# A change to a kernel

A Trainium2 kernel in Tile for eight cores. Each change is traced through the code before it is run; then its result is given, and at the end why.

## The inputs

From the reference program:

~~~python
kernel_name = 'mk_xattn_ffn_d2_seqx_r8_2553f0'
~~~

The reference program's inputs, by name, type and shape, before any split over the cores:

~~~text
x: bfloat16 [16, 64, 256]
ctx_512: bfloat16 [16, 64, 64]
L0_ffn_router_w: bfloat16 [8, 256]
L0_ffn_gate_w: bfloat16 [8, 512, 256]
L0_ffn_up_w: bfloat16 [8, 512, 256]
L0_ffn_down_w: bfloat16 [8, 256, 512]
L1_xattn_Wq: bfloat16 [2048, 256]
L1_xattn_w_kc_q: bfloat16 [16, 128, 192]
L1_xattn_w_kc_kv: bfloat16 [16, 128, 64]
L1_xattn_W_qr: bfloat16 [16, 192, 64]
L1_xattn_W_kr: bfloat16 [16, 64, 64]
L1_xattn_Wo: bfloat16 [256, 2048]
L1_ffn_weight: bfloat16 [256, 256]
L1_ffn_scale: bfloat16 [256]
L1_ffn_expert_masks: bfloat16 [32, 256, 256]
L1_ffn_router_w: bfloat16 [32, 256]
~~~

## The kernel

This version passes the check below. Parts that the changes do not touch are left out, as marked.

~~~python
import numpy as np
from concourse import mybir
F = mybir.dt.float32
B = mybir.dt.bfloat16
H = mybir.dt.float16
ALU = mybir.AluOpType
ACT = mybir.ActivationFunctionType
AX = mybir.AxisListType
EPS = 1e-5
RND = 1536.0
I16 = mybir.dt.int16
C8 = ("core_a", "core_b", "hbm")
GROUPS = [list(range(8))]
def input_shard_spec():
    return {
        "x": (C8, None, None),
        "ctx_512": (C8, None, None),
        "L0_ffn_gate_w": (C8, None, None),
        "L0_ffn_up_w": (C8, None, None),
        "L0_ffn_down_w": (C8, None, None),
        "L1_xattn_Wq": (C8, None),
        "L1_xattn_w_kc_q": (C8, None, None),
        "L1_xattn_w_kc_kv": (C8, None, None),
        "L1_xattn_W_qr": (C8, None, None),
        "L1_xattn_W_kr": (C8, None, None),
        "L1_xattn_Wo": (None, C8),
        "L1_ffn_expert_masks": (C8, None, None),
    }
def _tables():
    ident = np.eye(128, dtype=np.float16)
    sel = np.zeros((128, 2, 2, 2, 64), np.float16)
    for kk in range(4):
        for half in range(2):
            for g in range(4):
                sel[32 * kk + kk * 8 + half * 4 + g, half, g // 2, g % 2, :] = 1
    s32 = np.arange(64, dtype=np.float32)
    def rope(dim):
        inv = (1.0 / 10000.0 ** (np.arange(0, dim, 2, dtype=np.float32) / dim)).astype(np.float32)
        f = s32[:, None] * inv[None, :]
        return np.repeat(np.sin(f), 2, axis=-1), np.repeat(np.cos(f), 2, axis=-1)
    sq, cq = rope(192)
    sk, ck = rope(64)
    c2 = np.zeros((128, 128), np.float16)
    c2[0:64, 0:64] = ck
    c2[64:128, 0:64] = ck
    sk2 = sk.copy()
    sk2[:, :32] *= -1
    c2[0:64, 64:128] = sk2
    c2[64:128, 64:128] = sk2
    rq = np.zeros((96, 2, 2, 2, 2, 64), np.float16)
    rq[:, 0, :, 0] = cq[:, :96].T[:, None, None, :]
    rq[:, 0, :, 1] = cq[:, 96:].T[:, None, None, :]
    rq[:, 1, :, 0] = sq[:, 96:].T[:, None, None, :]
    rq[:, 1, :, 1] = -sq[:, :96].T[:, None, None, :]
    cen = np.full((128, 2, 257), -1.0 / 256.0, np.float16)
    for c in range(2):
        cen[np.arange(128), c, c * 128 + np.arange(128)] += 1
    cen[:, :, 256] = 1.0 / 256.0
    return ident, sel.reshape(128, 512), c2, rq.reshape(96, 1024), cen.reshape(128, 514)
def kernel(tc, ins, outs):
    nc = tc.nc
    with nc.allow_low_precision(reason="fp16/bf16 operands"):
        with tc.sbuf_pool(name="sb", bufs=1) as p, tc.sbuf_pool(name="wk", bufs=3) as wk, \
                tc.psum_pool(name="pa", bufs=4) as pa, tc.psum_pool(name="pb", bufs=3) as pb, \
                tc.psum_pool(name="ph", bufs=1) as ph:
            ET = mybir.EngineType
            with tc.manual_schedule(engines={ET.PE, ET.DVE, ET.Activation, ET.Pool, ET.SP}):
                _emit(tc, ins, outs, p, wk, pa, pb, ph)
SCHEDULE = """
wpos/V/- rwp/PE/A trp/PE/A xcp/PE/A rwpx/S/- pos/V/- wneg/V/- wop1/PE/A xcpx/S/- neg/V/- trpx/V/- wop0/PE/B
ap1/PE/B trq/PE/B lgp/PE/A wop0x/S/- kvp/PE/A dp0/PE/B ap0/PE/A trqx/S/- gate0/PE/B lgpx/V/- up0/PE/A wop1x/S/-
mx8/V/- gate1/PE/A ap1x/S/- up1/PE/B nv1/V/- ga/V/- e8/S/- dT0/V/- rl0/S/- cw/V/- ap0x/V/- r20/S/- gate2/PE/B
rcs/V/- rl1/S/- ua/V/- comb/V/- diag0/G/- r21/S/- act0/V/- vp/PE/A up2/PE/B mm0/V/- rl2/S/- act1/V/- gate3/PE/A
vpx/S/- r22/S/- rl3/S/- vv0/V/- mp/PE/A mm1/V/- up3/PE/B ys0/G/- gate4/PE/A r23/S/- rv0/V/- act2/V/- vv1/V/-
rl4/S/- mpx/S/- tm0/G/- up4/PE/B mm2/V/- dp3/PE/A r24/S/- act3/V/- gate5/PE/B rl5/S/- rv1/V/- diag2/G/- tm1/G/-
vv2/V/- T0/PE/A mm3/V/- dT3/S/- rv2/V/- qt0/V/- up5/PE/A ys1/G/- vv3/V/- dp1/PE/B dp2/PE/B gate6/PE/A T1/PE/A
tm2/G/- act4/V/- r25/S/- dT2/S/- wsend/G/- rv3/V/- dT1/S/- up6/PE/B act5/V/- mm4/V/- gate7/PE/B ys2/G/- mm5/V/-
rl6/S/- r26/S/- qt1/V/- D0/PE/B tm3/G/- vv4/V/- vv5/V/- rl7/S/- T2/PE/A diag3/G/- act6/V/- y0/S/- D1/PE/A rv4/V/-
qt2/V/- mm6/V/- T3/PE/A ys3/G/- qt3/V/- rv5/V/- vv6/V/- kvT/S/- tm4/G/- up7/PE/B r27/S/- D2/PE/B act7/V/- T4/PE/A
rv6/V/- D3/PE/B y1/S/- tm5/G/- qt4/V/- mm7/V/- r1p/PE/A T5/PE/A ys4/G/- vv7/V/- tm6/G/- qt5/V/- D4/PE/A y4/S/-
T6/PE/B D5/PE/A rv7/V/- tm7/V/- T7/PE/A qt6/V/- qt7/V/- diag1/G/- ys6/G/- D6/PE/A y3/S/- y2/S/- y6/S/- D7/PE/B
K00/PE/B K21/PE/B K41/PE/A ys5/G/- wtp/PE/A ys7/G/- y5/V/- KM00/V/- K61/PE/A K01/PE/B KM41/V/- mk1/PE/A y7/S/-
KM01/S/- K40/PE/B wts/V/- KM61/S/- wm1/V/- mk0/PE/A x2send/G/- K60/PE/B heat_a/PE/- x2p/PE/A heat_b/PE/- KM60/V/-
KM40/S/- wm0/V/- mk3/PE/A h2t/V/- hp/PE/B heat_c/PE/- sq2/S/- K20/PE/B rw1T/S/- hT/V/- wm3/V/- Q5/PE/A Q4/PE/A
Q2/PE/B qb5/S/- Q6/PE/A KM21/V/- KM20/S/- qb4/V/- qc5/V/- qc4/V/- Q7/PE/B qs4/V/- Q3/PE/A rs2/G/- qb2/S/- qs5/G/-
qb6/S/- qc2/V/- S4/PE/B qs6/G/- we0/G/- qb7/S/- qs2/V/- Q1/PE/A qc6/V/- S5/PE/- qb3/S/- qc7/V/- qb1/S/- Q0/PE/B
mean2/V/- S6/PE/A qs7/V/- nx2/V/- S2/PE/B qc3/V/- qs3/G/- qc1/V/- qb0/S/- nx3/V/- NX2/PE/- qc0/V/- qs0/V/-
S3/PE/- NX3/PE/- nx1/V/- exp2/S/- S7/PE/A sm2/V/- nx4/V/- S0/PE/A rsm2/V/- qs1/G/- En2/G/- exp3/S/- sm3/V/-
S1/PE/- nx0/V/- rsm3/V/- NX1/PE/- En3/G/- NX4/PE/- exp1/S/- exp4/S/- sm1/V/- NX0/PE/- rsm1/V/- sm4/V/- exp0/S/-
wfs0/G/- ep2/PE/B ep3/PE/B En1/G/- ET2/S/- ET3/S/- cp3/PE/A sm0/V/- cp2/PE/B rsm4/V/- rsm0/V/- En0/V/- ep1/PE/A
mk2/PE/A ep0/PE/B we1/G/- cT3/S/- En4/V/- ET1/V/- ET0/V/- ao3/PE/- cT2/S/- ep4/PE/B cp1/PE/A ET4/V/- cp0/PE/B
cp4/PE/A xc2/V/- xc2u/G/- ao2/PE/- cT1/S/- wm2/V/- ao1/PE/- cT0/S/- ao0/PE/- cT4/S/- ao4/PE/- wfs1/G/-
"""
class _Ops:
    def __init__(self):
        self.ops = {}
    def add(self, name, eng, fn, deps=(), reads=(), alloc=(), rel=0.0, boost=0.0):
        assert name not in self.ops
        self.ops[name] = fn
    def issue(self, engines, bank):
        for item in SCHEDULE.split():
            name, e, b = item.split("/")
            bank[0] = b
            self.ops.pop(name)(engines[e])
        assert not self.ops
def _emit(tc, ins, outs, p, wk, pa, pb, ph):
    nc = tc.nc
    V, S, G, T = nc.vector, nc.scalar, nc.gpsimd, nc.tensor
    out = outs[0]
    id_np, sel_np, c2_np, rq_np, cen_np = _tables()
    id_d = nc.inline_tensor(id_np, name="tab_id")
    sel_d = nc.inline_tensor(sel_np, name="tab_sel")
    c2_d = nc.inline_tensor(c2_np, name="tab_k")
    cen_d = nc.inline_tensor(cen_np, name="tab_cen")
    rq_d = nc.inline_tensor(rq_np, name="tab_q")
    cnt = [0]
    def sb(shape, dt, name):
        cnt[0] += 1
        return p.tile(shape, dt, name=name, tag=f"{name}_{cnt[0]}")
    def w(shape, dt, name, tag=None):
        return wk.tile(shape, dt, name=name, tag=tag or name)
    def psA(shape, dt, name):
        return pa.tile(shape, dt, name=name, tag="A")
    def psB(shape, dt, name):
        return pb.tile(shape, dt, name=name, tag="B")
    def exchange(dst, stream):
        return tc.collective(replica_groups=GROUPS, shared_outs=[dst], sems=1, stream=stream)
    def send(cc, dst, src, kw=dict(repeat="R p f -> S p R f")):
        cc.remote_dma_broadcast_einops(dst, src, remote_sem=cc.sems[0], **kw)
        cc.wait_inc(cc.sems[0], 16, acquire=[dst])
    D = nc.sync.dma_start
    x = sb([128, 256], B, "x")
    D(out=x[:], in_=ins["x"][:].rearrange("b s d -> (b s) d"))
    ctx = sb([128, 2, 64], B, "ctx")
    cin = ins["ctx_512"][:].rearrange("b s d -> s b d")
    S.dma_start(out=ctx[0:64], in_=cin)
    identt = sb([128, 128], H, "ident")
    D(out=identt[:], in_=id_d[:])
    ident = identt[:]
    S.dma_start(out=ctx[64:128], in_=cin)
    wraw = {}
    for nm in ("gate", "up"):
        t = sb([128, 4, 256], B, nm + "_raw")
        D(out=t[:], in_=ins[f"L0_ffn_{nm}_w"][0].rearrange("(c p) d -> p c d", p=128))
        wraw[nm] = t
    sel = sb([128, 512], H, "sel")
    D(out=sel[:], in_=sel_d[:])
    wqr = sb([96, 2, 2, 64], B, "wqr")
    for half in range(2):
        D(out=wqr[:, half], in_=ins["L1_xattn_W_qr"][:, half * 96:(half + 1) * 96, :].rearrange("h q r -> q h r"))
    t = sb([128, 2, 512], B, "down_raw")
    D(out=t[:], in_=ins["L0_ffn_down_w"][0].rearrange("(c p) d -> p c d", p=128))
    wraw["down"] = t
    wkr = sb([64, 2, 64], B, "wkr")
    D(out=wkr[:], in_=ins["L1_xattn_W_kr"][:].rearrange("h d r -> d h r"))
    wq = sb([128, 2, 256], B, "wq")
    D(out=wq[:], in_=ins["L1_xattn_Wq"][:].rearrange("(h k) d -> k h d", k=128))
    kcq = sb([128, 2, 192], B, "kcq")
    D(out=kcq[:], in_=ins["L1_xattn_w_kc_q"][:].rearrange("h k q -> k h q"))
    kckv = sb([128, 2, 64], B, "kckv")
    D(out=kckv[:], in_=ins["L1_xattn_w_kc_kv"][:].rearrange("h k d -> k h d"))
    wo = sb([128, 2, 256], B, "wo")
# ... lines 163 to 181 left out
    hot = ph.tile([128, 512], F, name="hot", tag="hot")
    def heat(n, t=hot):
        for _ in range(n):
            T.matmul(t[:], lhsT=hz[:, 0:128], rhs=hz[:], start=True, stop=True)
# ... lines 186 to 189 left out
    V.memset(ones[:], 1.0)
    nm = sb([128, 32], H, "nm")
    V.memset(nm[:], 0.0)
    ctxz = sb([64, 2, 2, 4, 4, 4, 8], H, "ctxz")
    V.memset(ctxz[:], 0.0)
    VB = sb([128, 2, 8, 2, 9], H, "VB")
# ... lines 196 to 202 left out
    NW = 1218
    wsend = sb([128, NW], H, "wsend")
    wall_ = sb([128, 8, NW], H, "wall_")
    cc1 = exchange(rcv[:], "x1")
# ... lines 207 to 217 left out
    KB = sb([128, 2, 2, 4, 64], H, "KB")
# ... lines 219 to 252 left out
    def abs_sum(i, nmw):
        junk = w([128, 1024], B, "junk", "act")
        S.activation(junk[:], wraw[nmw][:].rearrange("p a c -> p (a c)"), ACT.Abs, accum_out=cols[:, i:i + 1])
# ... lines 256 to 270 left out
    def mean_abs(c0, c1_):
        totp = psB([128, 3], F, "totp")
        T.matmul(totp[:, c0:c1_], lhsT=ones[:], rhs=cols[:, c0:c1_], start=True, stop=True)
        return totp
    def thresholds(totp, c0, c1_):
        V.tensor_scalar(bw[:, c0:c1_], totp[:, c0:c1_], 1.0 / 131072.0, EPS, ALU.mult, ALU.max)
        V.tensor_scalar(th[:, c0:c1_], bw[:, c0:c1_], 0.5, None, ALU.mult)
        V.tensor_scalar(nth[:, c0:c1_], bw[:, c0:c1_], -0.5, None, ALU.mult)
    for pr in range(2):
        for kk in (2 * pr, 2 * pr + 1):
            V.tensor_reduce(nm[:, kk * 8:kk * 8 + 8], Sb[kk][:].rearrange("p h g t -> p (h g) t"), axis=AX.X, op=ALU.max, negate=True)
        nm4 = sb([128, 4, 32], H, "nm4")
        V.tensor_copy(nm4[:], nm[:].unsqueeze(1).to_broadcast([128, 4, 32]))
        if pr == 1:
            totp = mean_abs(0, 3)
# ... lines 286 to 303 left out
    def compare(i, nmw):
        raw = wraw[nmw][:].rearrange("p a c -> p (a c)")
        pos = w([128, 1024], B, "pos", "rl")
        neg = w([128, 1024], B, "neg", "r2")
        V.tensor_scalar(pos[:], raw, th[:, i:i + 1], None, ALU.is_gt)
        V.tensor_scalar(neg[:], raw, nth[:, i:i + 1], None, ALU.is_lt)
        tern[nmw] = (pos, neg)
    wT = {}
    def transpose_weight(nmw):
        wt = sb([128, 1024], B, nmw + "T")
        pos, neg = tern[nmw]
        for j in range(2):
            wp = psB([128, 512], F, "wp")
            for c in range(4):
                o = c * 256 + j * 128
                T.matmul(wp[:, c * 128:(c + 1) * 128], lhsT=pos[:, o:o + 128], rhs=identb[:], start=True, stop=False)
                T.matmul(wp[:, c * 128:(c + 1) * 128], lhsT=neg[:, o:o + 128], rhs=nident[:], start=False, stop=True)
            S.copy(wt[:, j * 512:(j + 1) * 512], wp[:])
        wT[nmw] = wt
    def transpose_down():
        wt = sb([128, 4, 258], H, "downT")
        pos, neg = tern["down"]
        for ic in range(4):
            wp = psB([128, 257], F, "wp")
            for hc in range(2):
                o = hc * 512 + ic * 128
                T.matmul(wp[:], lhsT=pos[:, o:o + 128], rhs=cen[:, hc], start=hc == 0, stop=False)
                T.matmul(wp[:], lhsT=neg[:, o:o + 128], rhs=ncen[:, hc], start=False, stop=hc == 1)
            S.copy(wt[:, ic, 0:257], wp[:])
        wT["down"] = wt
# ... lines 334 to 355 left out
    def centre(a, b_, name):
        xs = sb([128, 256], F, name)
        sm_ = sb([128, 1], F, name + "sm")
        V.tensor_tensor_reduce(out=xs[:], in0=a, in1=b_, scale=1.0, scalar=0.0, op0=ALU.add, op1=ALU.add, accum_out=sm_[:])
        nmn = sb([128, 1], F, name + "nm")
        V.tensor_scalar(nmn[:], sm_[:], -1.0 / 256.0, None, ALU.mult)
        return xs, nmn
    def rstd(xc_, name, up=1.0):
        ssq = sb([128, 1], F, name + "sq")
        jk = w([128, 256], F, "sqj", "qb")
        S.activation(jk[:], xc_, ACT.Square, accum_out=ssq[:])
        ve = sb([128, 1], F, name + "ve")
        rs = sb([128, 1], F, name + "rs")
        def finish():
            G.tensor_scalar(ve[:], ssq[:], 1.0 / 256.0, EPS / (up * up), ALU.mult, ALU.add)
            G.tensor_tensor(rs[:], ve[:], nhalf[:], ALU.pow)
        return rs, finish
# ... lines 373 to 381 left out
    UP = 64.0
# ... lines 383 to 401 left out
    G.memset(y[:, :, 257:258], 0.0)
    G.memset(wsend[:, 1217:1218], 0.0)
    rcf = rcv[:, :, 256:258].bitcast(F).rearrange("p r o -> p (r o)")
    ga = sb([128, 8], F, "ga")
    ua = sb([128, 8], F, "ua")
    wqrT = sb([128, 192], B, "wqrT")
    wkrT = sb([128, 64], B, "wkrT")
# ... lines 409 to 411 left out
    lg = sb([128, 8], F, "lg")
    mx8 = sb([128, 8], F, "mx8")
    nv1 = sb([128, 1], F, "nv1")
    e8 = sb([128, 8], F, "e8")
    cw = sb([128, 8], F, "cw")
    cs = sb([128, 1], F, "cs")
    rcs = sb([128, 1], F, "rcs")
    comb = sb([128, 8], F, "comb")
    diag = sb([128, 8, 128], H, "diag")
    def Aall(c, r, lo, n):
        return wall_[:, r, c * 384 + lo:c * 384 + lo + n]
    P = _Ops()
    cls = [None]
    f = {}
    X1_AT = 3.1
    def op(name, eng, deps=(), reads=(), alloc=(), rel=0.0, boost=0.0):
        def reg(fn):
            P.add(name, eng, fn, deps, reads, alloc, rel, boost)
            return fn
        return reg
    def copy(e, o_, i_):
        (S.copy if e is S else V.tensor_copy)(o_, i_)
    def psP(shape, dt, name):
        return (psA if cls[0] == "A" else psB)(shape, dt, name)
    def pair(name, pe, ev, mk, out_, view=lambda t: t, deps=()):
        def go(e):
            f[name] = mk()
        P.add(name, {"PE": pe}, go, deps=deps, alloc=["P"])
        P.add(name + "x", ev, lambda e: copy(e, out_, view(f[name])), reads=[name])
    def mk_trp():
        t = psP([128, 2, 96], B, "trp")
        for half in range(2):
            T.transpose(t[:, half], wqr[:, half].rearrange("q h r -> q (h r)"), identb[0:96, 0:96])
        return t
    def mk_trp2():
        t = psP([128, 64], B, "trp2")
        T.transpose(t[:], wkr[:].rearrange("d h r -> d (h r)"), identb[0:64, 0:64])
        return t
    def mk_xcp():
        t = psP([128, 2, 128], F, "xcp")
        for half in range(2):
            T.transpose(t[:, half], xc[:, half * 128:(half + 1) * 128], identf[:])
        return t
    def mk_rwp():
        t = psP([128, 2, 8], B, "rwp")
        for half in range(2):
            T.transpose(t[:, half], rw0[:, half * 128:(half + 1) * 128], identb[0:8, 0:8])
        return t
    pair("trp", .12, {"V": .17, "S": .2}, mk_trp, wqrT[:], lambda t: t[:].rearrange("p a c -> p (a c)"))
    pair("trq", .04, {"V": .1, "S": .13}, mk_trp2, wkrT[:], lambda t: t[:])
    pair("xcp", .3, {"V": .33, "S": .26}, mk_xcp, xcT[:], lambda t: t[:])
    pair("rwp", .1, {"V": .08, "S": .13}, mk_rwp, rw0T[:], lambda t: t[:])
    for h in range(2):
        def mk_wop(h=h):
            t = psP([128, 257], F, "wop")
            for c in range(2):
                T.matmul(t[:], lhsT=wo[:, c, h * 128:(h + 1) * 128], rhs=cen[:, c], start=c == 0, stop=c == 1)
            return t
        pair(f"wop{h}", .26, {"S": .27, "V": .33}, mk_wop, woT[:, h, 0:257], lambda t: t[:])
    def mk_lgp():
        t = psP([128, 8], F, "lgp")
        for half in range(2):
            T.matmul(t[:], lhsT=xcT[:, half], rhs=rw0T[:, half], start=half == 0, stop=half == 1)
        return t
    pair("lgp", .3, {"V": .07, "S": .13}, mk_lgp, lg[:], lambda t: t[:], deps=["xcpx", "rwpx"])
    for c in range(2):
        def mk_ap(c=c):
            t = psP([128, 384], F, "ap")
            for h in range(2):
                T.matmul(t[:, h * 192:(h + 1) * 192], lhsT=wq[:, h, c * 128:(c + 1) * 128], rhs=kcq[:, h], start=True, stop=True)
            return t
        pair(f"ap{c}", .2, {"S": .37, "V": .46}, mk_ap, wsend[:, c * 384:(c + 1) * 384], lambda t: t[:])
    def mk_mp():
        t = psP([128, 192], F, "mp")
        for h in range(2):
            T.matmul(t[64 * h:64 * h + 64], lhsT=wkrT[64 * h:64 * h + 64], rhs=wqrT[64 * h:64 * h + 64], start=True, stop=True, tile_position=(64 * h, 64 * h))
        return t
    pair("mp", .1, {"V": .27, "S": .21}, mk_mp, wsend[:, 768:960], lambda t: t[:], deps=["trpx", "trqx"])
    def mk_vp():
        t = psP([128, 257], F, "vp")
        for h in range(2):
            T.matmul(t[64 * h:64 * h + 64], lhsT=kckv[:, h], rhs=woT[:, h, 0:257], start=True, stop=True, tile_position=(0, 64 * h))
        return t
    pair("vp", .22, {"V": .33, "S": .27}, mk_vp, wsend[:, 960:1217], lambda t: t[:], deps=["wop0x", "wop1x"])
    @op("ga", {"V": .13}, rel=X1_AT)
    def _(e):
        V.tensor_scalar(ga[:], rcf, bw[:, 0:1], None, ALU.mult)
    @op("ua", {"V": .13}, rel=X1_AT)
    def _(e):
        V.tensor_scalar(ua[:], rcf, bu127[:], None, ALU.mult)
    @op("mx8", {"V": .08}, deps=["lgpx"])
    def _(e):
        V.max(mx8[:], lg[:])
    @op("nv1", {"V": .07}, deps=["mx8"])
    def _(e):
        V.scalar_tensor_tensor(nv1[:], mx8[:, 0:1], -1.0, rs1[:], ALU.mult, ALU.mult)
    def combine_diag(q):
        G.tensor_tensor(diag[:, 2 * q:2 * q + 2], ident.unsqueeze(1).to_broadcast([128, 2, 128]),
                        comb[:, 2 * q:2 * q + 2].unsqueeze(2).to_broadcast([128, 2, 128]), ALU.mult)
    def ffn_ops(r):
        def first(nm):
            def go(e):
                t = f[nm, r] = psP([128, 512], F, nm)
                for half in range(2):
                    T.matmul(t[:], lhsT=rcv[:, r, half * 128:(half + 1) * 128].bitcast(B), rhs=wT[nm][:, half * 512:(half + 1) * 512], start=half == 0, stop=half == 1)
            return go
        P.add(f"gate{r}", {"PE": .53}, first("gate"), rel=X1_AT, deps=[f"up{r - 1}"] if r else [], alloc=["P"])
        P.add(f"up{r}", {"PE": .53}, first("up"), deps=[f"gate{r}"], alloc=["P"])
        @op(f"rl{r}", {"S": .57}, deps=["ga"], reads=[f"gate{r}"], alloc=["rl"])
        def _(e):
            f["rl", r] = w([128, 512], F, "rl")
            S.activation(f["rl", r][:], f["gate", r][:], ACT.Relu, scale=ga[:, r:r + 1])
        @op(f"r2{r}", {"S": .52}, reads=[f"rl{r}"], alloc=["r2"])
        def _(e):
            f["r2", r] = w([128, 512], F, "r2")
            S.activation(f["r2", r][:], f["rl", r][:], ACT.Square)
        @op(f"act{r}", {"V": .66}, deps=["ua"], reads=[f"up{r}", f"r2{r}"], alloc=["act"])
        def _(e):
            f["act", r] = w([128, 512], F, "act")
            V.scalar_tensor_tensor(f["act", r][:], f["up", r][:], ua[:, r:r + 1], f["r2", r][:], ALU.mult, ALU.mult)
        @op(f"mm{r}", {"V": .6}, reads=[f"act{r}"], alloc=["mm"])
        def _(e):
            f["mm", r] = w([128, 1], F, "mm")
            V.tensor_reduce(f["mm", r][:], f["act", r][:], axis=AX.X, op=ALU.max, apply_absolute_value=True)
        @op(f"vv{r}", {"V": .07}, reads=[f"mm{r}"], alloc=["vv"])
        def _(e):
            f["vv", r] = w([128, 1], F, "vv")
            V.tensor_scalar(f["vv", r][:], f["mm", r][:], 1.0 / 127.0, EPS, ALU.mult, ALU.max)
        @op(f"rv{r}", {"V": .07}, reads=[f"vv{r}"], alloc=["rv"])
        def _(e):
            f["rv", r] = w([128, 1], F, "rv")
            V.reciprocal(f["rv", r][:], f["vv", r][:])
        @op(f"tm{r}", {"V": .4, "G": .66}, reads=[f"act{r}", f"rv{r}"], alloc=["tm"])
        def _(e):
            f["tm", r] = w([128, 512], H, "tm")
            e.tensor_scalar(f["tm", r][:], f["act", r][:], f["rv", r][:], RND, ALU.mult, ALU.add)
        @op(f"ys{r}", {"G": .14}, reads=[f"vv{r}"], alloc=["ys"])
        def _(e):
            f["ys", r] = w([128, 1], F, "ys")
            G.tensor_tensor(f["ys", r][:], f["vv", r][:], bd127[:], ALU.mult)
        @op(f"T{r}", {"PE": .26}, deps=[f"D{r - 2}"] if r >= 2 else [], reads=[f"tm{r}"], alloc=["P"])
        def _(e):
            f["qtp", r] = psP([128, 512], H, "qtp")
            for ic in range(4):
                T.transpose(f["qtp", r][:, ic * 128:(ic + 1) * 128], f["tm", r][:, ic * 128:(ic + 1) * 128], ident)
        @op(f"qt{r}", {"V": .33}, reads=[f"T{r}"], alloc=["qt"])
        def _(e):
            f["qt", r] = w([128, 512], B, "qt")
            V.tensor_scalar(f["qt", r][:], f["qtp", r][:], RND, 127.0, ALU.subtract, ALU.min)
        @op(f"D{r}", {"PE": .53}, deps=[f"dT{i}" for i in range(4)], reads=[f"qt{r}"], alloc=["P"])
        def _(e):
            f["yp", r] = psP([128, 257], F, "yp")
            for ic in range(4):
                T.matmul(f["yp", r][:], lhsT=f["qt", r][:, ic * 128:(ic + 1) * 128], rhs=wT["down"][:, ic, 0:257], start=ic == 0, stop=ic == 3)
        @op(f"y{r}", {"S": .36, "V": .36}, reads=[f"D{r}", f"ys{r}"], boost=(7 - r) * 2.0)
        def _(e):
            if e is S:
                S.activation(y[:, r, 0:257], f["yp", r][:], ACT.Copy, scale=f["ys", r][:])
            else:
                V.tensor_scalar(y[:, r, 0:257], f["yp", r][:], f["ys", r][:], None, ALU.mult)
    @op("wsend", {"G": .3}, deps=["ap0x", "ap1x", "mpx", "vpx"], rel=2.5)
    def _(e):
        send(cc, wall_[:], wsend[:])
        ccw.__exit__(None, None, None)
        f["cc2"] = exchange(yr[:], "x2")
        f["c2"] = f["cc2"].__enter__()
    dt_ = sb([128, 4, 258], H, "downT")
    wT["down"] = dt_
    for nm, tag, o_ in (("pos", "rl", ALU.is_gt), ("neg", "r2", ALU.is_lt)):
        def go(e, nm=nm, tag=tag, o_=o_):
            f[nm] = w([128, 1024], B, nm, tag)
            V.tensor_scalar(f[nm][:], wraw["down"][:].rearrange("p a c -> p (a c)"), (th if nm == "pos" else nth)[:, 2:3], None, o_)
        P.add(nm, {"V": .4}, go, alloc=[tag])
    for ic in range(4):
        def go(e, ic=ic):
            f["dp", ic] = wp = psP([128, 257], F, "wp")
            for hc in range(2):
                o = hc * 512 + ic * 128
                T.matmul(wp[:], lhsT=f["pos"][:, o:o + 128], rhs=cen[:, hc], start=hc == 0, stop=False)
                T.matmul(wp[:], lhsT=f["neg"][:, o:o + 128], rhs=ncen[:, hc], start=False, stop=hc == 1)
        P.add(f"dp{ic}", {"PE": .53}, go, reads=["pos", "neg"], alloc=["P"])
        def go(e, ic=ic):
            copy(e, dt_[:, ic, 0:257], f["dp", ic][:])
        P.add(f"dT{ic}", {"S": .27, "V": .33}, go, reads=[f"dp{ic}"])
    @op("e8", {"S": .29}, deps=["nv1"])
    def _(e):
        S.activation(e8[:], lg[:], ACT.Exp, bias=nv1[:], scale=rs1[:])
    @op("cw", {"V": .14}, deps=["e8"])
    def _(e):
        V.scalar_tensor_tensor(cw[:], lg[:], mx8[:, 1:2], e8[:], ALU.is_ge, ALU.mult, accum_out=cs[:])
    @op("rcs", {"V": .07}, deps=["cw"])
    def _(e):
        V.reciprocal(rcs[:], cs[:])
    @op("comb", {"V": .13}, deps=["rcs"])
    def _(e):
        V.tensor_scalar(comb[:], cw[:], rcs[:], None, ALU.mult)
    for q in range(4):
        P.add(f"diag{q}", {"G": .57}, lambda e, q=q: combine_diag(q), deps=["comb"])
    kvT = sb([128, 128], H, "kvT")
    KM = sb([96, 2, 8, 2, 128], H, "KM")
    @op("kvp", {"PE": .17}, alloc=["P"])
    def _(e):
        f["kvp"] = kvp = psP([128, 128], F, "kvp")
        for b in range(2):
            for d in range(2):
                T.matmul(kvp[64 * d:64 * d + 64, 64 * b:64 * b + 64], lhsT=kvr[64 * d:64 * d + 64, b], rhs=ident[64 * d:64 * d + 64, 64 * d:64 * d + 64], start=True, stop=True, tile_position=(64 * d, 64 * d))
    @op("kvT", {"S": .16}, reads=["kvp"])
    def _(e):
        S.copy(kvT[:], f["kvp"][:])
    for r in range(0, 8, 2):
        for h in range(2):
            def go(e, r=r, h=h):
                f["kmp", r, h] = t = psP([96, 2, 2, 128], F, "kmp")
                for rr in range(2):
                    for half in range(2):
                        T.matmul(t[:, rr, half], lhsT=wall_[64 * h:64 * h + 64, r + rr, 768 + half * 96:768 + (half + 1) * 96], rhs=kvT[64 * h:64 * h + 64], start=True, stop=True, tile_position=(64 * h, 0))
            P.add(f"K{r}{h}", {"PE": .27}, go, deps=["kvT", ("wsend", 6.9)], alloc=["P"])
            def go(e, r=r, h=h):
                copy(e, KM[:, h, r:r + 2], f["kmp", r, h][:])
            P.add(f"KM{r}{h}", {"S": .48, "V": .6}, go, reads=[f"K{r}{h}"])
    wpos = sb([128, 512], B, "wpos")
    wneg = sb([128, 512], B, "wneg")
    fwf = fw[:].rearrange("p c i -> p (c i)")
    P.add("wpos", {"V": .2}, lambda e: V.tensor_scalar(wpos[:], fwf, 0.25, None, ALU.is_gt))
    P.add("wneg", {"V": .2}, lambda e: V.tensor_scalar(wneg[:], fwf, -0.25, None, ALU.is_lt))
    wts = sb([128, 2, 256], B, "wts")
    Wall = [sb([128, 8, 1024], B, f"Wall{e}") for e in range(2)]
    wms = [sb([128, 1024], B, f"wm{e}") for e in range(2)]
    @op("wtp", {"PE": .53}, deps=["wpos", "wneg"], alloc=["P"])
    def _(e):
        f["wtp"] = wtp = psP([128, 2, 256], F, "wtp")
        for ic in range(2):
            for oc in range(2):
                o = oc * 256 + ic * 128
                T.matmul(wtp[:, ic, oc * 128:(oc + 1) * 128], lhsT=wpos[:, o:o + 128], rhs=identb[:], start=True, stop=False)
                T.matmul(wtp[:, ic, oc * 128:(oc + 1) * 128], lhsT=wneg[:, o:o + 128], rhs=nident[:], start=False, stop=True)
    @op("wts", {"V": .6}, reads=["wtp"])
    def _(e):
        V.tensor_tensor(wts[:], f["wtp"][:], fsc[:].unsqueeze(1).to_broadcast([128, 2, 256]), ALU.mult)
    for m in range(4):
        def go(e, m=m):
            f["mk", m] = t = psP([128, 2, 256], B, "mkp")
            for ic in range(2):
                for oc in range(2):
                    T.transpose(t[:, ic, oc * 128:(oc + 1) * 128], msk[:, m, oc, ic * 128:(ic + 1) * 128], identb[:])
        P.add(f"mk{m}", {"PE": .27}, go, deps=["wtp"], alloc=["P"])
        def go(e, m=m):
            V.tensor_tensor(wms[m // 2][:, (m % 2) * 512:(m % 2 + 1) * 512], f["mk", m][:].rearrange("p a c -> p (a c)"), wts[:].rearrange("p a c -> p (a c)"), ALU.mult)
        P.add(f"wm{m}", {"V": .34}, go, deps=["wts"], reads=[f"mk{m}"])
    for r in range(8):
        ffn_ops(r)
    @op("x2send", {"G": .1}, deps=[f"y{r}" for r in range(8)] + [f"diag{q}" for q in range(4)])
    def _(e):
        send(f["c2"], yr[:], y[:], dict(rearrange="R p S f -> S p R f"))
        f["cc2"].__exit__(None, None, None)
    for i in range(2):
        def go(e, i=i):
            f["wf", i] = exchange(Wall[i][:], f"wf{i}")
            f["wfc", i] = f["wf", i].__enter__()
        P.add(f"we{i}", {"G": .05}, go, deps=["x2send" if i == 0 else "wfs0"], rel=33.0 * i)
        def go(e, i=i):
            send(f["wfc", i], Wall[i][:], wms[i][:])
            f["wf", i].__exit__(None, None, None)
        P.add(f"wfs{i}", {"G": .3}, go, deps=[(f"we{i}", 2.4), f"wm{2 * i}", f"wm{2 * i + 1}"], rel=39.0 * i, boost=6.0 - 4 * i)
    h2t = sb([128, 256], H, "h2t")
    hT = sb([128, 2, 128], H, "hT")
    xc2 = sb([128, 256], F, "xc2")
    mean2 = sb([128, 1], F, "mean2")
    xc2u = sb([128, 256], F, "xc2u")
    GR = [(0, 1), (2, 3), (4, 5), (6,), (7,)]
    @op("x2p", {"PE": 1.0}, deps=[("x2send", 2.25)], alloc=["P"])
    def _(e):
        f["x2p"] = psP([128, 257], F, "x2p")
        for i in range(8):
            T.matmul(f["x2p"][:], lhsT=diag[:, i], rhs=yr[:, i, 0:257], start=i == 0, stop=i == 7)
    @op("h2t", {"V": .34}, reads=["x2p"])
    def _(e):
        V.scalar_tensor_tensor(h2t[:], f["x2p"][:, 0:256], 1.0 / UP, xcs[:], ALU.mult, ALU.add)
    @op("sq2", {"S": .4}, deps=["h2t"], alloc=["qb"])
    def _(e):
        f["rs2"], f["fin2"] = rstd(h2t[:], "l2", UP)
    @op("rs2", {"G": .7}, reads=["sq2"], boost=3.0)
    def _(e):
        f["fin2"]()
    @op("hp", {"PE": .13}, deps=["h2t"], alloc=["P"])
    def _(e):
        f["hp"] = psP([128, 2, 128], H, "hp")
        for half in range(2):
            T.transpose(f["hp"][:, half], h2t[:, half * 128:(half + 1) * 128], ident)
    @op("hT", {"V": .2}, reads=["hp"])
    def _(e):
        V.tensor_copy(hT[:], f["hp"][:])
    @op("xc2", {"V": .34}, reads=["x2p"], boost=6.0)
    def _(e):
        V.scalar_tensor_tensor(xc2[:], f["x2p"][:, 0:256], 1.0 / UP, xcs[:], ALU.mult, ALU.add)
    @op("mean2", {"V": .07}, reads=["x2p"], boost=6.0)
    def _(e):
        V.tensor_tensor(mean2[:], f["x2p"][:, 256:257], nmean[:], ALU.subtract)
    @op("xc2u", {"G": .36}, deps=["xc2"])
    def _(e):
        G.tensor_scalar(xc2u[:], xc2[:], UP, 0.0, ALU.mult, ALU.add)
    aop = hot[:, 0:257]
    n_ao = [0]
    n_q = [0, 0]
    for nm_, n_h in (('a', 4), ('b', 1), ('c', 1)):
        P.add('heat_' + nm_, {}, lambda e, n_h=n_h: heat(n_h))
    def query_ops(r):
        @op(f"Q{r}", {"PE": .53}, deps=["hT"], alloc=["P"])
        def _(e):
            f["Q", r] = t = psP([96, 2, 2, 128], F, "qbp")
            for h in range(2):
                for half in range(2):
                    for c in range(2):
                        T.matmul(t[:, h, half], lhsT=Aall(c, r, h * 192 + half * 96, 96), rhs=hT[:, c], start=c == 0, stop=c == 1)
        @op(f"qb{r}", {"S": .48, "V": .6}, reads=[f"Q{r}"], alloc=["qb"])
        def _(e):
            f["qb", r] = w([96, 512], H, "qb")
            copy(e, f["qb", r][:], f["Q", r][:].rearrange("p h a t -> p (h a t)"))
        for i, nm in enumerate(("qc", "qs")):
            def go(e, i=i, nm=nm):
                f[nm, r] = t = p.tile([96, 2, 2, 128], H, name=nm, tag=f"{nm}{n_q[i] % 4}")
                n_q[i] += 1
                e.tensor_tensor(t[:].rearrange("p h a t -> p (h a t)"), f["qb", r][:], rot_t[:, i], ALU.mult)
            P.add(f"{nm}{r}", {"V": .34, "G": 1.11} if nm == "qs" else {"V": .34}, go, reads=[f"qb{r}"], alloc=[nm])
    def group_ops(g):
        rs = GR[g]
        n = len(rs)
        two = n == 2
        s0 = f"S{rs[0]}"
        all_s = [f"S{r}" for r in rs]
        for j, r in enumerate(rs):
            def go(e, j=j, r=r):
                if j == 0:
                    f["sc", g] = psP([128, n, 2, 64], F, "sc")
                sc, qc, qs = f["sc", g], f["qc", r], f["qs", r]
                for h in range(2):
                    for b in range(2):
                        terms = [(qc, 0, 0), (qc, 1, 1), (qs, 1, 0), (qs, 0, 1)]
                        for i, (qq, a, kh) in enumerate(terms):
                            T.matmul(sc[64 * b:64 * b + 64, j, h], lhsT=qq[:, h, a, 64 * b:64 * b + 64], rhs=KM[:, h, r, kh, 64 * b:64 * b + 64],
                                     start=j == 0 and h == 0 and i == 0, stop=i == 3, tile_position=(0, 64 * b), skip_group_check=True)
            P.add(f"S{r}", {"PE": .33}, go, deps=[f"KM{r // 2 * 2}{h}" for h in range(2)],
                  reads=[f"qc{r}", f"qs{r}"] + ([s0] if j else []), alloc=[] if j else ["P"])
        @op(f"nx{g}", {"V": .34 if two else .2}, reads=all_s, alloc=["nx"])
        def _(e):
            f["nx", g] = w([128, 2 * n], F, "nx")
            V.tensor_reduce(f["nx", g][:], f["sc", g][:].rearrange("p j h l -> p (j h) l"), axis=AX.X, op=ALU.max, negate=True)
        @op(f"NX{g}", {"PE": .4 if two else .25}, reads=[f"nx{g}", s0])
        def _(e):
            T.matmul(f["sc", g][:].rearrange("p j h l -> p (j h) l"), lhsT=identf[:], rhs=f["nx", g][:].unsqueeze(2).to_broadcast([128, 2 * n, 64]),
                     start=False, stop=True, skip_group_check=True)
        @op(f"exp{g}", {"S": .36 if two else .25}, deps=["rs2"], reads=[f"NX{g}", s0], alloc=["E"])
        def _(e):
            f["E", g] = w([128, 2 * n, 64], H, "E")
            S.activation(f["E", g][:], f["sc", g][:].rearrange("p j h l -> p (j h) l"), ACT.Exp, scale=f["rs2"][:])
        @op(f"sm{g}", {"V": .34 if two else .2}, reads=[f"exp{g}"], alloc=["sm"])
        def _(e):
            f["sm", g] = w([128, 2 * n], F, "sm")
            V.tensor_reduce(f["sm", g][:], f["E", g][:], axis=AX.X, op=ALU.add)
        @op(f"rsm{g}", {"V": .09}, reads=[f"sm{g}"], alloc=["rsm"])
        def _(e):
            f["rsm", g] = w([128, 2 * n], F, "rsm")
            V.reciprocal(f["rsm", g][:], f["sm", g][:])
        @op(f"En{g}", {"V": .34 if two else .2, "G": .57 if two else .35}, reads=[f"exp{g}", f"rsm{g}"], alloc=["En"])
        def _(e):
            f["En", g] = w([128, 2 * n, 64], H, "En")
            e.tensor_tensor(f["En", g][:], f["E", g][:], f["rsm", g][:].unsqueeze(2).to_broadcast([128, 2 * n, 64]), ALU.mult)
        @op(f"ep{g}", {"PE": .13 if two else .07}, reads=[f"En{g}"], alloc=["P"])
        def _(e):
            f["ep", g] = psP([128, n, 128], H, "ep")
            for j in range(n):
                T.transpose(f["ep", g][:, j], f["En", g][:, 2 * j:2 * j + 2].rearrange("p h l -> p (h l)"), ident)
        @op(f"ET{g}", {"S": .26 if two else .16, "V": .25 if two else .15}, reads=[f"ep{g}"], alloc=["ET"])
        def _(e):
            f["ET", g] = w([128, n, 128], H, "ET")
            copy(e, f["ET", g][:], f["ep", g][:])
        @op(f"cp{g}", {"PE": .2 if two else .13}, reads=[f"ET{g}"], alloc=["P"])
        def _(e):
            f["cp", g] = cp = psP([128, n, 2, 64], F, "cp")
            for j in range(n):
                for b in range(2):
                    for h in range(2):
                        T.matmul(cp[64 * h:64 * h + 64, j, b], lhsT=kvr[64 * h:64 * h + 64, b], rhs=f["ET", g][64 * h:64 * h + 64, j, 64 * b:64 * b + 64], start=True, stop=True, tile_position=(64 * h, 64 * h))
        @op(f"cT{g}", {"S": .26 if two else .16, "V": .34 if two else .2}, reads=[f"cp{g}"], alloc=["cT"])
        def _(e):
            f["cT", g] = w([128, n, 128], H, "cT")
            copy(e, f["cT", g][:], f["cp", g][:].rearrange("p j b s -> p j (b s)"))
        @op(f"ao{g}", {"PE": .13 * n}, reads=[f"cT{g}"], boost=(len(GR) - g) * 2.0)
        def _(e):
            for j, r in enumerate(rs):
                T.matmul(aop, lhsT=f["cT", g][:, j], rhs=wall_[:, r, 960:1217], start=n_ao[0] == 0, stop=n_ao[0] == 7)
                n_ao[0] += 1
    for r in range(8):
        query_ops(r)
    for g in range(len(GR)):
        group_ops(g)
    rw1T = sb([128, 2, 32], B, "rw1T")
    @op("r1p", {"PE": .14}, alloc=["P"])
    def _(e):
        f["r1p"] = psP([128, 2, 32], B, "r1p")
        for half in range(2):
            T.transpose(f["r1p"][:, half], rw1[:, half * 128:(half + 1) * 128], identb[0:32, 0:32])
    @op("rw1T", {"S": .1}, reads=["r1p"])
    def _(e):
        S.copy(rw1T[:], f["r1p"][:])
    P.issue(dict(PE=T, V=V, S=S, G=G), cls)
    aop = hot[:, 0:257]
    OC = [(0, 128), (128, 64), (192, 64)]
    yp3 = [psA([128, 512], F, "y3") for _ in range(2)]
    hx = yp3[0]
    heat(2, hx)
    h3 = sb([128, 256], H, "h3")
    V.scalar_tensor_tensor(h3[:], aop[:, 0:256], 1.0 / UP, xc2[:], ALU.mult, ALU.add)
    rs3, rs3_fin = rstd(h3[:], "l3", UP)
    rs3_fin()
# ... lines 827 to 833 left out
    for half in range(2):
        T.matmul(l3p[:], lhsT=h3T[:, half], rhs=rw1T[:, half], start=half == 0, stop=half == 1)
    heat(2, hx)
    mx3 = sb([128, 1], F, "mx3")
# ... lines 838 to 840 left out
    amean = sb([128, 1], F, "amean")
    V.tensor_tensor(amean[:], aop[:, 256:257], mean2[:], ALU.add)
    nmx3 = sb([128, 1], F, "nmx3")
    V.scalar_tensor_tensor(nmx3[:], mx3[:], -1.0, rs3[:], ALU.mult, ALU.mult)
    xms = {}
    CH = [(0, 0, 2), (0, 2, 2), (0, 4, 4)] + [(e, r0, 4) for e in range(1, 4) for r0 in (0, 4)]
    NC_ = len(CH)
    def pick(g):
        e, r0, n = CH[g]
        ohp = (psA if g % 3 == 2 else psB)([128, n, 128], F, "ohp")
        for j in range(n):
            eg = (r0 + j) * 4 + e
            T.matmul(ohp[:, j], lhsT=oh[:, eg:eg + 1].to_broadcast([128, 128]), rhs=ident, start=True, stop=True)
        ohb = w([128, n, 128], H, "ohb", "tm")
        S.copy(ohb[:], ohp[:])
        xm = w([128, 2, n, 128], H, "xm", ("rl", "r2", "act")[g % 3])
        V.tensor_tensor(xm[:], h3T[:].unsqueeze(2).to_broadcast([128, 2, n, 128]), ohb[:].unsqueeze(1).to_broadcast([128, 2, n, 128]), ALU.mult)
        xms[g] = xm
    def apply(g, oc):
        e, r0, n = CH[g]
        for j in range(n):
            for half in range(2):
                o = (e % 2) * 512 + half * 256 + OC[oc][0]
                T.matmul(yp3[oc][:, 0:OC[oc][1]], lhsT=xms[g][:, half, j], rhs=Wall[e // 2][:, r0 + j, o:o + OC[oc][1]],
                         start=(g == 0 and j == 0 and half == 0), stop=(g == NC_ - 1 and j == n - 1 and half == 1))
    fall = sb([128, 8, 256], B, "fall")
    fin = [sb([128, n], B, f"fin{c0}") for c0, n in OC]
    AH = 4
# ... lines 869 to 875 left out
    def route_weight():
        S.activation(e3[:], l3p[:], ACT.Exp, bias=nmx3[:], scale=rs3[:], accum_out=s3[:])
        V.reciprocal(rs3s[:], s3[:])
        V.tensor_tensor(tw[:], rs3s[:], rs3[:], ALU.mult)
        V.scalar_tensor_tensor(x3[:], aop[:, 0:256], amean[:], xc2u[:], ALU.add, ALU.add)
    late = sb([128, 1], F, "late")
    outr = out[:].rearrange("(r b) s d -> (b s) r d", r=8)
    def store(eng, oc):
        c0, n = OC[oc]
        eng.dma_start(out=outr[:, :, c0:c0 + n], in_=fall[:, :, c0:c0 + n])
    for oc in range(len(OC)):
# ... lines 887 to 889 left out
        if oc == 2:
            yp3.append(psA([128, 512], F, "y3"))
        for g in range(NC_):
            apply(g, oc)
# ... lines 894 to 907 left out
~~~

## The check

Each version is built for the chip and then run in the instruction-level simulator with its race detector on. The run must end, and the outputs must be finite and agree with the reference within bounds. A version can fail by a data race, a semaphore race, a deadlock, NaN or inf, wrong values, a read of memory that it has not written, or a refusal by the build. The simulator fills memory that was never written with NaN and refuses most reads of bytes that still belong to an earlier tile. Tile gives a tile its slot at its first write; tiles of one tag take their slots in the order in which the code first writes them, while other ready work may be reordered; a deadlock over slots is found when the kernel is built.

## Change 1, to the kernel above

~~~diff
--- before.py
+++ after.py
@@ -67,29 +67,30 @@
             with tc.manual_schedule(engines={ET.PE, ET.DVE, ET.Activation, ET.Pool, ET.SP}):
                 _emit(tc, ins, outs, p, wk, pa, pb, ph)
 SCHEDULE = """
-wpos/V/- rwp/PE/A trp/PE/A xcp/PE/A rwpx/S/- pos/V/- wneg/V/- wop1/PE/A xcpx/S/- neg/V/- trpx/V/- wop0/PE/B
-ap1/PE/B trq/PE/B lgp/PE/A wop0x/S/- kvp/PE/A dp0/PE/B ap0/PE/A trqx/S/- gate0/PE/B lgpx/V/- up0/PE/A wop1x/S/-
-mx8/V/- gate1/PE/A ap1x/S/- up1/PE/B nv1/V/- ga/V/- e8/S/- dT0/V/- rl0/S/- cw/V/- ap0x/V/- r20/S/- gate2/PE/B
-rcs/V/- rl1/S/- ua/V/- comb/V/- diag0/G/- r21/S/- act0/V/- vp/PE/A up2/PE/B mm0/V/- rl2/S/- act1/V/- gate3/PE/A
-vpx/S/- r22/S/- rl3/S/- vv0/V/- mp/PE/A mm1/V/- up3/PE/B ys0/G/- gate4/PE/A r23/S/- rv0/V/- act2/V/- vv1/V/-
-rl4/S/- mpx/S/- tm0/G/- up4/PE/B mm2/V/- dp3/PE/A r24/S/- act3/V/- gate5/PE/B rl5/S/- rv1/V/- diag2/G/- tm1/G/-
-vv2/V/- T0/PE/A mm3/V/- dT3/S/- rv2/V/- qt0/V/- up5/PE/A ys1/G/- vv3/V/- dp1/PE/B dp2/PE/B gate6/PE/A T1/PE/A
-tm2/G/- act4/V/- r25/S/- dT2/S/- wsend/G/- rv3/V/- dT1/S/- up6/PE/B act5/V/- mm4/V/- gate7/PE/B ys2/G/- mm5/V/-
-rl6/S/- r26/S/- qt1/V/- D0/PE/B tm3/G/- vv4/V/- vv5/V/- rl7/S/- T2/PE/A diag3/G/- act6/V/- y0/S/- D1/PE/A rv4/V/-
-qt2/V/- mm6/V/- T3/PE/A ys3/G/- qt3/V/- rv5/V/- vv6/V/- kvT/S/- tm4/G/- up7/PE/B r27/S/- D2/PE/B act7/V/- T4/PE/A
-rv6/V/- D3/PE/B y1/S/- tm5/G/- qt4/V/- mm7/V/- r1p/PE/A T5/PE/A ys4/G/- vv7/V/- tm6/G/- qt5/V/- D4/PE/A y4/S/-
-T6/PE/B D5/PE/A rv7/V/- tm7/V/- T7/PE/A qt6/V/- qt7/V/- diag1/G/- ys6/G/- D6/PE/A y3/S/- y2/S/- y6/S/- D7/PE/B
-K00/PE/B K21/PE/B K41/PE/A ys5/G/- wtp/PE/A ys7/G/- y5/V/- KM00/V/- K61/PE/A K01/PE/B KM41/V/- mk1/PE/A y7/S/-
-KM01/S/- K40/PE/B wts/V/- KM61/S/- wm1/V/- mk0/PE/A x2send/G/- K60/PE/B heat_a/PE/- x2p/PE/A heat_b/PE/- KM60/V/-
-KM40/S/- wm0/V/- mk3/PE/A h2t/V/- hp/PE/B heat_c/PE/- sq2/S/- K20/PE/B rw1T/S/- hT/V/- wm3/V/- Q5/PE/A Q4/PE/A
-Q2/PE/B qb5/S/- Q6/PE/A KM21/V/- KM20/S/- qb4/V/- qc5/V/- qc4/V/- Q7/PE/B qs4/V/- Q3/PE/A rs2/G/- qb2/S/- qs5/G/-
-qb6/S/- qc2/V/- S4/PE/B qs6/G/- we0/G/- qb7/S/- qs2/V/- Q1/PE/A qc6/V/- S5/PE/- qb3/S/- qc7/V/- qb1/S/- Q0/PE/B
-mean2/V/- S6/PE/A qs7/V/- nx2/V/- S2/PE/B qc3/V/- qs3/G/- qc1/V/- qb0/S/- nx3/V/- NX2/PE/- qc0/V/- qs0/V/-
-S3/PE/- NX3/PE/- nx1/V/- exp2/S/- S7/PE/A sm2/V/- nx4/V/- S0/PE/A rsm2/V/- qs1/G/- En2/G/- exp3/S/- sm3/V/-
-S1/PE/- nx0/V/- rsm3/V/- NX1/PE/- En3/G/- NX4/PE/- exp1/S/- exp4/S/- sm1/V/- NX0/PE/- rsm1/V/- sm4/V/- exp0/S/-
-wfs0/G/- ep2/PE/B ep3/PE/B En1/G/- ET2/S/- ET3/S/- cp3/PE/A sm0/V/- cp2/PE/B rsm4/V/- rsm0/V/- En0/V/- ep1/PE/A
-mk2/PE/A ep0/PE/B we1/G/- cT3/S/- En4/V/- ET1/V/- ET0/V/- ao3/PE/- cT2/S/- ep4/PE/B cp1/PE/A ET4/V/- cp0/PE/B
-cp4/PE/A xc2/V/- xc2u/G/- ao2/PE/- cT1/S/- wm2/V/- ao1/PE/- cT0/S/- ao0/PE/- cT4/S/- ao4/PE/- wfs1/G/-
+neg/V/- rwp/PE/A ap1/PE/A xcp/PE/A wneg/V/- ap0/PE/A rwpx/V/- pos/V/- trp/PE/B xcpx/S/- ap0x/S/- ap1x/V/-
+wop1/PE/B wop0/PE/B lgp/PE/A dp2/PE/A wop1x/S/- lgpx/S/- wop0x/S/- wpos/V/- mx8/V/- nv1/V/- dp3/PE/A gate0/PE/B
+ga/V/- e8/S/- trpx/S/- up0/PE/A trq/PE/A gate1/PE/B ua/V/- cw/V/- rcs/V/- dT2/V/- trqx/V/- up1/PE/B rl0/S/-
+comb/V/- gate2/PE/A vp/PE/B r20/S/- kvp/PE/A rl1/S/- dT3/V/- up2/PE/A r21/S/- rl2/S/- gate3/PE/B vpx/S/- act0/V/-
+diag3/G/- r22/S/- up3/PE/A diag1/G/- mm0/V/- rl3/S/- act1/V/- r23/S/- vv0/V/- mp/PE/A gate4/PE/B up4/PE/B mm1/V/-
+rv0/V/- rl4/S/- diag0/G/- ys0/G/- act2/V/- diag2/G/- gate5/PE/B vv1/V/- tm0/G/- mm2/V/- T0/PE/A rv1/V/- mpx/S/-
+act3/V/- vv2/V/- tm1/G/- qt0/V/- up5/PE/B r24/S/- rv2/V/- gate6/PE/A dp1/PE/A dp0/PE/A rl5/S/- mm3/V/- wsend/G/-
+r25/S/- kvT/S/- T1/PE/B tm2/G/- ys2/G/- rl6/S/- act4/V/- vv3/V/- act5/V/- dT0/S/- up6/PE/A r26/S/- r1p/PE/B
+ys1/G/- rv3/V/- mm4/V/- gate7/PE/A tm3/G/- mm5/V/- vv4/V/- dT1/S/- D0/PE/A qt1/V/- T2/PE/B act6/V/- rv4/V/-
+tm4/G/- vv5/V/- D1/PE/A qt2/V/- rl7/S/- T3/PE/A up7/PE/B y0/S/- ys4/G/- r27/S/- rv5/V/- D2/PE/A mm6/V/- tm5/G/-
+T4/PE/A rw1T/S/- qt3/V/- y1/S/- ys3/G/- vv6/V/- D3/PE/B K40/PE/B act7/V/- rv6/V/- qt4/V/- tm6/G/- T5/PE/A mm7/V/-
+D4/PE/A y3/S/- vv7/V/- T6/PE/B ys7/G/- qt5/V/- y4/S/- ys5/G/- D5/PE/A rv7/V/- tm7/V/- T7/PE/B y2/S/- qt6/V/-
+D6/PE/A qt7/V/- D7/PE/A wtp/PE/A KM40/V/- y5/S/- ys6/G/- y7/V/- K60/PE/B mk2/PE/A y6/S/- mk1/PE/B KM60/S/-
+wts/V/- K20/PE/B x2send/G/- wm1/V/- KM20/S/- K21/PE/A K01/PE/A mk0/PE/A K41/PE/B mk3/PE/B heat_a/PE/- x2p/PE/B
+heat_b/PE/- wm2/V/- KM01/V/- wm0/V/- K61/PE/A wm3/V/- h2t/V/- xc2/V/- K00/PE/A KM21/S/- hp/PE/A heat_c/PE/-
+sq2/S/- mean2/V/- hT/V/- we0/G/- wfs0/G/- Q6/PE/A KM00/V/- KM61/S/- KM41/S/- qb6/S/- Q4/PE/B qs6/V/- qb4/S/-
+Q2/PE/B qc6/V/- Q3/PE/A qc4/V/- rs2/G/- Q7/PE/A qs4/V/- qb2/S/- Q5/PE/B qb3/S/- qb7/S/- S6/PE/A Q1/PE/A qs2/V/-
+qc2/V/- qs3/G/- qc3/V/- S2/PE/B Q0/PE/B qb5/S/- we1/G/- qs7/V/- qs5/G/- S3/PE/- qc7/V/- qb1/S/- S7/PE/A qb0/S/-
+qc5/V/- nx3/V/- NX3/PE/- nx1/V/- S4/PE/A qs0/V/- NX1/PE/- qc0/V/- qc1/V/- nx4/V/- S5/PE/- exp3/S/- sm3/V/-
+nx2/V/- qs1/G/- rsm3/V/- wfs1/G/- S0/PE/B S1/PE/- exp1/S/- sm1/V/- En3/G/- NX4/PE/- nx0/V/- NX2/PE/- exp4/S/-
+rsm1/V/- sm4/V/- exp2/S/- En1/V/- rsm4/V/- NX0/PE/- sm2/V/- ep3/PE/A En4/G/- ep1/PE/B rsm2/V/- exp0/S/- sm0/V/-
+ep4/PE/A ET3/S/- ET1/S/- cp1/PE/B cp3/PE/A En2/G/- rsm0/V/- ET4/S/- ep2/PE/A cp4/PE/B cT1/S/- En0/V/- ET2/V/-
+ep0/PE/A ET0/V/- cT3/S/- xc2u/G/- ao1/PE/- ao3/PE/- cp2/PE/B cp0/PE/A cT4/S/- ao4/PE/- cT2/S/- ao2/PE/- cT0/S/-
+ao0/PE/-
 """
 class _Ops:
     def __init__(self):
@@ -668,18 +669,18 @@
         def go(e, i=i):
             f["wf", i] = exchange(Wall[i][:], f"wf{i}")
             f["wfc", i] = f["wf", i].__enter__()
-        P.add(f"we{i}", {"G": .05}, go, deps=["x2send" if i == 0 else "wfs0"], rel=33.0 * i)
+        P.add(f"we{i}", {"G": .05}, go, deps=["x2send" if i == 0 else ("wfs0", 4.3)])
         def go(e, i=i):
             send(f["wfc", i], Wall[i][:], wms[i][:])
             f["wf", i].__exit__(None, None, None)
-        P.add(f"wfs{i}", {"G": .3}, go, deps=[(f"we{i}", 2.4), f"wm{2 * i}", f"wm{2 * i + 1}"], rel=39.0 * i, boost=6.0 - 4 * i)
+        P.add(f"wfs{i}", {"G": .3}, go, deps=[(f"we{i}", 2.4), f"wm{2 * i}", f"wm{2 * i + 1}"], boost=6.0 - 4 * i)
     h2t = sb([128, 256], H, "h2t")
     hT = sb([128, 2, 128], H, "hT")
     xc2 = sb([128, 256], F, "xc2")
     mean2 = sb([128, 1], F, "mean2")
     xc2u = sb([128, 256], F, "xc2u")
     GR = [(0, 1), (2, 3), (4, 5), (6,), (7,)]
-    @op("x2p", {"PE": 1.0}, deps=[("x2send", 2.25)], alloc=["P"])
+    @op("x2p", {"PE": 1.25}, deps=[("x2send", 2.25)], alloc=["P"])
     def _(e):
         f["x2p"] = psP([128, 257], F, "x2p")
         for i in range(8):
@@ -693,7 +694,7 @@
     @op("rs2", {"G": .7}, reads=["sq2"], boost=3.0)
     def _(e):
         f["fin2"]()
-    @op("hp", {"PE": .13}, deps=["h2t"], alloc=["P"])
+    @op("hp", {"PE": .38}, deps=["h2t"], alloc=["P"])
     def _(e):
         f["hp"] = psP([128, 2, 128], H, "hp")
         for half in range(2):
~~~

### Trace

**Step 1. The diff, hunk by hunk.**
- Hunk 1 replaces the `SCHEDULE` string. It changes the issue order on PE, V, S and G, and the A or B choice for PSUM tiles. It also changes the order of first writes for every `wk` tag and the count behind `tag=f"{nm}{n_q[i] % 4}"`.
- Hunk 2 changes `deps` and `rel` of `we{i}` and `wfs{i}`.
- Hunk 3 changes the cost of `x2p` from 1.0 to 1.25.
- Hunk 4 changes the cost of `hp` from .13 to .38.

**Step 2. Hunks 2 to 4.** `add` stores only the function: `self.ops[name] = fn`. Its `eng`, `deps`, `rel` and `boost` are dropped, so these hunks emit nothing different. Only the string matters, and its order must itself respect every dependency and slot.

**Step 3. Early data order.** Does any op precede its producer?
- `neg` and `pos` precede `dp2`.
- `xcpx` and `rwpx` precede `lgp`.
- `wop1x` and `wop0x` precede `vp`; `trpx` and `trqx` precede `mp`.
- `dT2`, `dT3`, `dT0`, `dT1` all precede `D0`, which reads every `wT["down"][:, ic]`.
- `ap0x`, `ap1x`, `vpx`, `mpx` precede `wsend`; `kvT` and `wsend` precede `K40`.

No producer comes late here.

**Step 4. PSUM tag A (4 slots) and tag B (3), live tiles in list order.**
- First trips: `rwp, ap1, xcp, ap0` fill A. All are copied out by `ap1x`, except `lgp`, which comes later and finds slots free. B takes `trp, wop1, wop0`; `wop1x` and `wop0x` free two before `gate0`.
- Next, A holds `dp2, dp3, up0, trq`; `dT2` and `trqx` free two before `gate2` and `kvp`. At `up2`, A is `up0, gate2, kvp, up2`.
- Middle: at `mp`, A is `kvp, up2, up3, mp`. At `T0` it is `kvp, up3, mp, T0`. At `dp0` it is `kvp, gate6, dp1, dp0`.
- At `T4`, A is `D1, T3, D2, T4`. At `D4` it is `D2, D3, T5, D4`. At `wtp` it is `D5, D6, D7, wtp`. At `mk0` it is `mk2, K21, K01, mk0`.
- B reaches 3 at `T7` (`K40, T6, T7`) and at `x2p` (`K41, mk3, x2p`).

Neither tag goes over its count, so PSUM capacity holds through these trips.

**Step 5. The three-slot `wk` tags.** Does `ys` starve? Its write order is 0, 2, 1, 4, 3, 7, 5, 6. `ys4` needs `y0`, `ys3` needs `y1`, `ys7` needs `y3`, `ys5` needs `y4`, `ys6` needs `y2` or `y5`; each stands earlier in the list. For `vv`, at `vv3` the live set is 1, 2, 3, and at `vv7` it is 5, 6, 7. `act` peaks at three with 4, 5, 6, after `tm3` has released 3. `r2` peaks at `neg, r22, r23`, released in time by `act2`. These tags all close in list order.

**Step 6. Exchange ops.** `x2send` follows all of `y0`–`y7` and `diag0`–`diag3`. `we0, wfs0` follow `wm0, wm1`; `we1, wfs1` follow `wm2, wm3`. Every core runs the same order, so each send finds its `wms` written. The entry of `ccw` is in the left-out part and is not judged.

**Step 7. The rotating `qc` tags.** These are not a free pool: `p` has `bufs=1`, and `t = p.tile(..., tag=f"{nm}{n_q[i] % 4}")` names one slot by issue count. In the new list the `qc` order is 6, 4, 2, 3, 7, 5, 0, 1. Hence:
- `qc6` → `qc0`, `qc4` → `qc1`, `qc2` → `qc2`, `qc3` → `qc3`
- `qc7` → `qc0`, needing `qc6` released by `S6`. `S6` stands earlier, so this one is fine.
- `qc5` → `qc1`, needing `qc4` released.

Who reads `qc4`? Only `S4`, through `qc = f["qc", r]` and `lhsT=qq[:, h, a, ...]` with r = 4. So the first write of `qc5` waits for `S4`.

**Step 8. Where does `S4` stand?** The relevant stretch reads:
`S3/PE/- qc7/V/- qb1/S/- S7/PE/A qb0/S/- qc5/V/- nx3/V/- NX3/PE/- nx1/V/- S4/PE/A`

`S4` is listed after `qc5`. That alone need not be fatal, since PE runs its own queue. The question is whether PE can reach `S4` while V stands at `qc5`.
- V queue: `qc7`, `qc5`, `nx3`, `nx1`.
- PE queue: `S3`, `S7`, `NX3`, `S4`.

`S3` needs `qc3` and `qs3`, and `S7` needs `qc7` and `qs7`; all are issued before the blockage, so PE gets past them. Next is `NX3`, for group 3 = `(6,)`. It has `rhs=f["nx", g][:]`, written only by the `V.tensor_reduce(f["nx", g][:], ...)` of `nx3`. `nx3` is behind `qc5` on V.

The circle is: `qc5` waits for `S4` (slot `qc1`); `S4` is behind `NX3` on PE; `NX3` waits for `nx3` (data); `nx3` is behind `qc5` on V.

**Step 9. Can anything break the circle?** Could V pass `qc5`? `tc.manual_schedule(engines={ET.PE, ET.DVE, ...})` names both engines, so their order is the written one. The Trainium skill's PSUM page also says the VectorE queue is strict FIFO and that matmuls start and complete in program order; only weight loads are pulled ahead. Could `qc5` use another slot? `qc2` and `qc3` become free after `S2` and `S3`, but the tag string fixes `qc1`. Could `NX3` start without `nx3`? It reads that tile, so it cannot.

The old list avoided this. Its `qc` order was 5, 4, 2, 6, 7, 3, 1, 0, and `S5`, `S4`, `S2`, `S6` each stood before the reuse of their slot.

**Step 10. The rest, briefly.** `qs` order is 6, 4, 2, 3, 7, 5, 0, 1. `qs5` on G takes `qs1` and also waits for `S4`, so G stalls on the same event. `qs0` and `qs1` reuse the slots of `qs2` and `qs3`, already released by `S2` and `S3`. `xc2u` follows `xc2`, and `mean2` follows `x2p`.

**Step 11. Weighing.** The data order and the PSUM counts traced above hold. The fixed slot `qc1` gives a circular wait between V and PE that depends on no timing, so it would be met on every schedule respecting the written order. Since it is a cycle over a tile slot, the build should report it before any simulation. The remaining doubt is whether the builder lets V issue `nx3` ahead of `qc5` despite the manual schedule. The forecast is a deadlock.

Verdict before the run: it deadlocks (chance of passing: 6 in 100).

### Result

The version deadlocked.

~~~text
concourse.bass_interp.DeadlockException: Deadlock detected!
Tile qc_1211 (needed by I-1212, InstTensorTensor from kernel.py::735) is waiting for a slot of tag 'qc1' of pool 'sb' (bufs=1); all of that tag's slots are held by qc_1073.
Tile qs_1170 (needed by I-1171, InstTensorTensor from kernel.py::735) is waiting for a slot of tag 'qs1' of pool 'sb' (bufs=1); all of that tag's slots are held by qs_1086.
If the tiles on a line above must be live at the same time, raise bufs= for their tag or give some of them another tag.
Core 0, ins I-1214, InstTensorReduce from kernel.py::759 deadlocked waiting for instruction I-1212, InstTensorTensor from kernel.py::735 to start in instruction I-1214
Core 0, ins I-1215, InstMatmult from kernel.py::762 deadlocked waiting for instruction I-1214, InstTensorReduce from kernel.py::759 to complete in instruction I-1215
Core 0, ins I-1217, InstTensorReduce from kernel.py::759 deadlocked waiting for instruction I-1214, InstTensorReduce from kernel.py::759 to start in instruction I-1217
Core 0, ins I-1219, InstMatmult from kernel.py::752 deadlocked waiting for instruction I-1215, InstMatmult from kernel.py::762 to start in instruction I-1219
Core 0, ins I-1220, InstMatmult from kernel.py::752 deadlocked waiting for instruction I-1219, InstMatmult from kernel.py::752 to start in instruction I-1220
Core 0, ins I-1221, InstMatmult from kernel.py::752 deadlocked waiting for instruction I-1220, InstMatmult from kernel.py::752 to start in instruction I-1221
Core 0, ins I-1224, InstMatmult from kernel.py::752 deadlocked waiting for instruction I-1222, InstM
~~~

## Trying a fix

Steps 8 and 10 found this. `qc_1211` and `qs_1170` wait for `qc1` and `qs1`, held by `qc_1073` and `qs_1086`, whose reader `S4` is I-1219 to I-1222, behind I-1215 and I-1214. The message is cut. `S4` must precede both `qs5` and `qc5`.

~~~diff
--- before.py
+++ after.py
@@ -85,6 +85,6 @@
 sq2/S/- mean2/V/- hT/V/- we0/G/- wfs0/G/- Q6/PE/A KM00/V/- KM61/S/- KM41/S/- qb6/S/- Q4/PE/B qs6/V/- qb4/S/-
 Q2/PE/B qc6/V/- Q3/PE/A qc4/V/- rs2/G/- Q7/PE/A qs4/V/- qb2/S/- Q5/PE/B qb3/S/- qb7/S/- S6/PE/A Q1/PE/A qs2/V/-
-qc2/V/- qs3/G/- qc3/V/- S2/PE/B Q0/PE/B qb5/S/- we1/G/- qs7/V/- qs5/G/- S3/PE/- qc7/V/- qb1/S/- S7/PE/A qb0/S/-
-qc5/V/- nx3/V/- NX3/PE/- nx1/V/- S4/PE/A qs0/V/- NX1/PE/- qc0/V/- qc1/V/- nx4/V/- S5/PE/- exp3/S/- sm3/V/-
+qc2/V/- qs3/G/- qc3/V/- S2/PE/B Q0/PE/B S4/PE/A qb5/S/- we1/G/- qs7/V/- qs5/G/- S3/PE/- qc7/V/- qb1/S/- S7/PE/A qb0/S/-
+qc5/V/- nx3/V/- NX3/PE/- nx1/V/- qs0/V/- NX1/PE/- qc0/V/- qc1/V/- nx4/V/- S5/PE/- exp3/S/- sm3/V/-
 nx2/V/- qs1/G/- rsm3/V/- wfs1/G/- S0/PE/B S1/PE/- exp1/S/- sm1/V/- En3/G/- NX4/PE/- nx0/V/- NX2/PE/- exp4/S/-
 rsm1/V/- sm4/V/- exp2/S/- En1/V/- rsm4/V/- NX0/PE/- sm2/V/- ep3/PE/A En4/G/- ep1/PE/B rsm2/V/- exp0/S/- sm0/V/-
~~~

`qc4`, `qs4`, `KM40` and `KM41` all stand before the new `S4`, so both slots come free before `qs5` and `qc5`. The score tile now lives longer in tag A, which holds at most three of four: `S6`, `Q1`, `S4`, then `S6`, `S4`, `S7`. The later softmax tags fit in list order. The left-out lines and a race that the deadlock hid remain the risk, and it is small. Chance of passing: 90 in 100.

The patched version passed the check.

The run confirms that moving `S4` cures the deadlock for the check; the patched version was not run on a chip. It gives up the late place of `S4`, so a tag A slot is held longer. "`S4` is I-1219 to I-1222" is false: its loops issue 16 matmuls. "`S4` must precede both" is too strong: the circle needs `S4` behind `NX3`, so ahead of `NX3` on PE likely suffices. Another possible place, not tried, is the modulus: with five tags each for `qc` and `qs`, `qc5` and `qs5` would displace `qc6` and `qs6`, whose reader `S6` is listed earlier, at the cost of more SBUF.

## Why change 1 failed

The deciding rule is that a tile of a one-buffer tag waits until its holder is released, and that under `manual_schedule` an engine that it names cannot pass the waiting write. It comes from the code and the message. Before the change the same tag line was safe, because the order 5, 4, 2, 6, 7, 3, 1, 0 put `S5`, `S4`, `S2` and `S6` before each reuse.

On a chip. The build stops while the instructions are being ordered, so no program exists and nothing reaches a chip.

The trace in hindsight. Steps 7 and 8 decided it and hold. The message prints their circle except for one link, that `S4` is the reader which would release `qc4`; that link comes from the code.

Step 4 is false in "At `D4` it is `D2, D3, T5, D4`": the list has `D3/PE/B`, so tag A holds three, `D2, T5, D4`.

Step 5 is false in "at `vv3` the live set is 1, 2, 3": `rv2` and `ys2` are listed earlier, so it is 1 and 3.

Step 1 is false in three places. The diff has three hunks, not four, since the `x2p` cost stands in the same hunk as `we{i}` and `wfs{i}`. The new list also does not change the order of first writes for every `wk` tag: `mm` and `vv`, for example, run 0 to 7 in both lists. And the diff changes `deps` and `rel` of `we{i}` but only `rel` of `wfs{i}`, whose `deps` stay as they were.

None of these touches the outcome. The result settles the doubt in step 11: V did not pass `qc5`. Step 6 left the entry of `ccw` to lines not printed. Step 10's stall of `qs5` is confirmed by the message's second tile; in the patched version `S4` is listed before `qs5` as well.

To carry over. When a schedule is reordered and tiles take slots by a running count modulo n with one buffer each, recompute which tile each new one displaces, and check that its last reader can run without anything queued behind the new write on that engine.
